# A change to a kernel

A Trainium2 kernel in Tile. Each change is traced through the code before it is run; then its result is given, and at the end why.

## The inputs

From the reference program:

~~~python
kernel_name = 'mk_sandwich_d1_jaxref_r4_da72ca'
_drawn_inputs = setup_inputs
def setup_inputs(seed: int=0):
    np.random.seed(seed)
    _w = jnp.asarray
    def _L0_attn_setup():
        import jax, jax.numpy as jnp
        import numpy as np
        DIM = 256
        DIM_HEAD = 64
        HEADS = DIM // DIM_HEAD
        B, N = (2, 512)
        LN_EPS = 1e-05
        RMS_EPS = 1e-08
        def _rmsnorm(x, gamma):
            d = x.shape[-1]
            norm = jnp.linalg.norm(x, axis=-1, keepdims=True) * d ** (-0.5)
            return x / jnp.maximum(norm, RMS_EPS) * gamma
        def _layernorm(x, gamma, beta):
            mu = jnp.mean(x, axis=-1, keepdims=True)
            var = jnp.var(x, axis=-1, keepdims=True)
            return (x - mu) * jax.lax.rsqrt(var + LN_EPS) * gamma + beta
        key = jax.random.key(seed)
        ks = jax.random.split(key, 8)
        s = DIM ** (-0.5)
        return {'x': jax.random.normal(ks[0], (B, N, DIM), dtype=jnp.float32), 'ln_gamma': jnp.ones((DIM,), jnp.float32), 'ln_beta': jnp.zeros((DIM,), jnp.float32), 'q_gamma': jnp.ones((DIM_HEAD,), jnp.float32), 'k_gamma': jnp.ones((DIM_HEAD,), jnp.float32), 'w_q': jax.random.normal(ks[1], (DIM, DIM), jnp.float32) * s, 'w_k': jax.random.normal(ks[2], (DIM, DIM), jnp.float32) * s, 'w_v': jax.random.normal(ks[3], (DIM, DIM), jnp.float32) * s, 'w_o': jax.random.normal(ks[4], (DIM, DIM), jnp.float32) * s, 'b_o': jnp.zeros((DIM,), jnp.float32)}
    _L0_attn_in = _L0_attn_setup()
    def _L0_ffn_setup():
        import jax, jax.numpy as jnp
        import numpy as np
        B, S, H, E = (2, 2048, 256, 8)
        SCALE = 0.5
        key = jax.random.key(seed)
        k1, k2 = jax.random.split(key)
        x = jax.random.normal(k1, (B, S, H), dtype=jnp.float32)
        gate_w = jax.random.normal(k2, (E, H), dtype=jnp.float32) * 0.02
        coeff = SCALE * (1.0 + 0.05 * jnp.arange(E, dtype=jnp.float32))
        expert_w = coeff[:, None, None] * jnp.eye(H, dtype=jnp.float32)
        return {'x': x, 'gate_w': gate_w, 'expert_w': expert_w}
    _L0_ffn_in = _L0_ffn_setup()
    _d = {'L0_attn_x': _L0_attn_in['x'], 'L0_attn_ln_gamma': _L0_attn_in['ln_gamma'], 'L0_attn_ln_beta': _L0_attn_in['ln_beta'], 'L0_attn_q_gamma': _L0_attn_in['q_gamma'], 'L0_attn_k_gamma': _L0_attn_in['k_gamma'], 'L0_attn_w_q': _L0_attn_in['w_q'], 'L0_attn_w_k': _L0_attn_in['w_k'], 'L0_attn_w_v': _L0_attn_in['w_v'], 'L0_attn_w_o': _L0_attn_in['w_o'], 'L0_attn_b_o': _L0_attn_in['b_o'], 'L0_ffn_gate_w': _L0_ffn_in['gate_w'], 'L0_ffn_expert_w': _L0_ffn_in['expert_w']}
    _x0 = _d['L0_attn_x']
    _d['L0_attn_x'] = jax.random.normal(jax.random.fold_in(jax.random.key(seed), 1), (2, 2048, 256), dtype=_x0.dtype)
    del _x0
    return _d
def setup_inputs(seed=0):
    import zlib
    import numpy as np
    out = dict(_drawn_inputs(seed))
    spreads = {'L0_attn_ln_gamma': (1.0, 0.2),
     'L0_attn_ln_beta': (0.0, 0.1),
     'L0_attn_q_gamma': (1.0, 0.2),
     'L0_attn_k_gamma': (1.0, 0.2),
     'L0_attn_b_o': (0.0, 0.1)}
    factors = {}
    for name, (base, spread) in spreads.items():
        noise = np.random.default_rng([zlib.crc32(name.encode()), seed]).standard_normal(out[name].shape)
        drawn = base * np.exp(spread * noise) if base else spread * noise
        out[name] = jnp.asarray(drawn.astype(out[name].dtype))
    for name, factor in factors.items():
        out[name] = (out[name] * factor).astype(out[name].dtype)
    return out
~~~

## The kernel

This version passes the check below. Parts that the changes do not touch are left out, as marked.

~~~python
from contextlib import ExitStack
from typing import NamedTuple
import concourse.bass as bass
import concourse.tile as tile
from concourse import mybir
from concourse.masks import make_identity, make_upper_triangular
from concourse._compat import with_exitstack
F32 = mybir.dt.float32
I32 = mybir.dt.int32
U32 = mybir.dt.uint32
AF = mybir.ActivationFunctionType
ALU = mybir.AluOpType
# ... lines 13 to 17 left out
def kernel_body(
    ctx: ExitStack,
    tc: tile.TileContext,
    x: bass.AP,
    ln_gamma: bass.AP,
    ln_beta: bass.AP,
    q_gamma: bass.AP,
    k_gamma: bass.AP,
    w_q: bass.AP,
    w_k: bass.AP,
    w_v: bass.AP,
    w_o: bass.AP,
    b_o: bass.AP,
    gate_w: bass.AP,
    expert_w: bass.AP,
    out: bass.AP,
):
    nc = tc.nc
    P = 128
    B, N, D = x.shape
    E = gate_w.shape[0]
    DH = q_gamma.shape[0]
    H = D // DH
    NCH = D // P
    NT = N // P
    NTT = B * NT
    KB = 512
    NKB = N // KB
    QT4 = KB // P
    XG = 4
    HP = P // DH
    const = ctx.enter_context(tc.tile_pool(name="const", bufs=1))
    store = ctx.enter_context(tc.tile_pool(name="store", bufs=1))
# ... lines 51 to 78 left out
    early = ctx.enter_context(ExitStack())
    raw = early.enter_context(tc.tile_pool(name="raw_w", bufs=2))
# ... lines 81 to 88 left out
    half = const.tile([P, 1], F32, tag="half", name="half")
    nc.gpsimd.memset(half, 0.5)
# ... lines 91 to 97 left out
    for r in range(HP):
# ... lines 99 to 113 left out
    nc.gpsimd.tensor_tensor(bound, gmx2, half, ALU.pow)
# ... lines 115 to 120 left out
    def turn_weight(w, pt, dst, copy=nc.vector.tensor_copy):
        for ic in range(NCH):
            for oc in range(NCH):
                nc.tensor.transpose(
                    pt[:, ic * NCH + oc, :], w[:, oc, ic * P : (ic + 1) * P], ident
                )
        copy(dst, pt.rearrange("p (i o) c -> p i (o c)", i=NCH))
    psum_w = early.enter_context(
        tc.tile_pool(name="psum_w", bufs=2, space=bass.MemoryType.PSUM)
    )
    idle = psum_w.tile([P, P], F32, tag="idle", name="idle", bufs=1)
    for _ in range(18):
        nc.tensor.transpose(idle, ident, ident)
    for i, (w, name) in enumerate(((wq_raw, "pt_wq"), (wk_raw, "pt_wk"))):
        pt = psum_w.tile([P, KB // P, P], F32, tag="ps_w", name=name)
        turn_weight(w, pt, wqkT[:, :, i, :], nc.scalar.copy)
    early.close()
    def turn_gate(pt):
        for ic in range(NCH):
            nc.tensor.transpose(
                pt[:, ic, :E], gate_raw[:, ic * P : (ic + 1) * P], ident[:E, :E]
            )
        nc.vector.tensor_copy(gateT, pt[:, :NCH, :E])
    def choose(small, pg, t, pick=None):
# ... lines 145 to 147 left out
        nc.vector.scalar_tensor_tensor(tied, pg, top, eidx, ALU.is_equal, ALU.mult)
        first = small.tile([P, 1], F32, tag="first", name=f"first{t}")
        nc.vector.tensor_reduce(first, tied, AX.X, ALU.min)
        if pick is None:
            pick = small.tile([P, E], F32, tag="pick", name=f"pick{t}")
# ... lines 153 to 159 stand in the diff
        wv_raw = load_raw(raw, w_v, "wv_raw", nc.sync)
        wo_raw = load_raw(raw, w_o, "wo_raw", nc.sync)
        small = path.enter_context(tc.tile_pool(name="small_b", bufs=8))
        kv = path.enter_context(tc.tile_pool(name="kv", bufs=2))
        path.enter_context(
            tc.manual_schedule(
                engines={
                    mybir.EngineType.PE,
                    mybir.EngineType.DVE,
# ... lines 169 to 173 left out
        wk = path.enter_context(tc.tile_pool(name="wk", bufs=2))
        route = path.enter_context(tc.tile_pool(name="route", bufs=1))
        dram = path.enter_context(
            tc.tile_pool(name="dram", bufs=1, space=bass.MemoryType.DRAM)
# ... lines 178 to 180 left out
        before = route.tile([P, P], F32, tag="before", name="before")
# ... lines 182 to 187 left out
        def turn_values():
            turn_weight(wv_raw, four(ps_m("pt_wv")), wvT)
            yield
        def turn_rest():
            nc.gpsimd.tensor_scalar(g_q8, g_q, DH**-0.5, None, ALU.mult)
            yield
            turn_weight(wo_raw, four(ps_m("pt_wo")), woT)
            turn_gate(four(ps_m("pt_gate")))
            yield
        def tables():
            make_upper_triangular(nc, before, 1.0, diag=False)
            nc.gpsimd.memset(allones, 1.0)
            for r, step, per_partition in ((col, 1, 0), (col128, P, 0), (token, P, 1)):
                nc.gpsimd.iota(
                    r,
                    [[step, r.shape[-1]]],
                    base=0,
                    channel_multiplier=per_partition,
# ... lines 206 to 215 stand in the diff
            wait: float = 0.2
            take: str = ""
# ... lines 218 to 223 stand in the diff
        def rsqrt(dst, src, scale, shift, op):
            n = src.shape[-1]
            t = small.tile([P, 2 * H], F32, tag="rs_t", name="rs_t")
            nc.vector.tensor_scalar(t[:, :n], src, scale, shift, ALU.mult, op)
            nc.gpsimd.tensor_tensor(dst, t[:, :n], mhalf[:, :n], ALU.pow)
# ... lines 229 to 235 left out
        def norm(src, name, shift=None):
# ... lines 237 to 239 left out
            if attending:
                rsqrt(rs, mv[:, 1:2], 1.0, LN_EPS, ALU.add)
                nc.gpsimd.tensor_scalar(shift, mv[:, 0:1], rs, -1.0, ALU.mult, ALU.mult)
            else:
# ... lines 244 to 246 left out
                yield then("DVE", 0.4)
# ... lines 248 to 250 left out
        def norm_on_act(dst, src, name):
# ... lines 252 to 255 left out
            sq = wk.tile([P, 2 * D], F32, tag="sq", name=f"sq_{name}", bufs=1)
            nc.scalar.activation(sq[:, :D], dst, AF.Square, bias=less, accum_out=square)
            nc.scalar.activation(sd, square, AF.Sqrt, bias=eps, scale=1.0 / D)
            yield then("DVE", 0.2, give="m")
# ... lines 260 to 265 left out
        class Batch:
            def __init__(self, b):
                self.b = b
                self.QT = [None] * NKB
                self.done = set()
                self.KT = kv.tile([P, NCH, N], F32, tag="KT", name=f"KT{b}")
                self.V = kv.tile([P, NT, D], F32, tag="V", name=f"V{b}")
        def project(bt, t):
            n = f"{bt.b}_{t}"
# ... lines 275 to 285 stand in the diff
                )
            xnT = wk.tile([P, NCH, P], F32, tag="xnT", name=f"xnT_{n}")
            for c in range(NCH):
                nc.scalar.activation(
                    xnT[:, c, :],
                    pt[:, c * P : (c + 1) * P],
# ... lines 292 to 296 left out
            pqk = ps_m(f"pqk{n}")
# ... lines 298 to 305 left out
            pv = ps_m(f"pv{n}")
# ... lines 307 to 312 left out
                    stop=(c == NCH - 1),
                )
            qk = wk.tile([P, 2 * D], F32, tag="qk", name=f"qk_{n}", bufs=4)
            nc.scalar.copy(qk, pqk)
# ... lines 317 to 330 stand in the diff
            )
            yield
            pt = ps_m(f"pt_qk{n}")
            for c in range(2 * NCH):
                nc.tensor.transpose(
                    pt[:, c * P : (c + 1) * P], qk[:, c * P : (c + 1) * P], ident
                )
            cols = bass.ts(t, P)
            qb, j = divmod(t, QT4)
            if bt.QT[qb] is None:
                bt.QT[qb] = kv.tile([P, NCH, KB], F32, tag="QT", name=f"QT{n}", bufs=NKB + 1)
            pt3 = pt.rearrange("p (c n) -> p c n", n=P)
            qt = bt.QT[qb][:, :, bass.ts(j, P)]
# ... lines 344 to 350 left out
            bt.done.add(t)
            yield
        def expert_weights(e):
# ... lines 354 to 357 left out
            turn_weight(w, four(ps_m(f"pt_we{e}")), wt)
            for c in range(NCH):
                own = wt[:, c, c * P : (c + 1) * P]
                nc.vector.tensor_tensor(own, own, ident, ALU.add)
# ... lines 362 to 367 left out
        def more_room():
            for i in range(2):
                acc = wk.tile([P, HP, KB], F32, tag="acc", name=f"rows{i}", bufs=2)
                rows.extend(acc[:, r, i : i + D] for r in range(HP) for i in range(0, KB, D))
            p = wk.tile([P, HP, KB], F32, tag="p", name="spare", bufs=5)
            spare.extend(p[:, r, i : i + D] for r in range(HP) for i in range(0, KB, D))
# ... lines 374 to 380 left out
        def load_experts():
# ... lines 382 to 384 left out
            xg = wk.tile([P, 6, D], F32, tag="rows", name="rows", bufs=1)
            rows.extend(xg[:, i, :] for i in range(6))
            weD = kv.tile([P, NCH, E, D], F32, tag="KT", name="weD")
# ... lines 388 to 403 left out
        def order(gr):
            T, S, n = gr.T, gr.S, gr.name
            ps = ps_m(f"rank{n}")
# ... lines 407 to 411 left out
            def te(name):
                return wk.tile([P, NT, E], F32, tag="te", name=f"{name}{n}", bufs=3)[:, :T, :]
# ... lines 414 to 416 left out
            while k < T:
                more = te(f"upto{k}_")
                nc.vector.tensor_copy(more[:, :k, :], upto[:, :k, :])
                nc.vector.tensor_tensor(
                    more[:, k:, :], upto[:, k:, :], upto[:, : T - k, :], ALU.add
# ... lines 422 to 424 left out
            over = wk.tile([P, E, NT], F32, tag="over", name=f"over{n}", bufs=1)[:, :, :T]
# ... lines 426 to 431 left out
            tiles = small.tile([P, E], F32, tag="tiles", name=f"tiles{n}")
            nc.vector.tensor_reduce(tiles, over, AX.X, ALU.add)
            end = tiles
            k = 1
            while k < E:
                more = small.tile([P, E], F32, tag="tiles", name=f"end{k}_{n}")
                nc.vector.tensor_copy(more[:, :k], end[:, :k])
                nc.vector.tensor_tensor(more[:, k:], end[:, k:], end[:, : E - k], ALU.add)
# ... lines 440 to 445 left out
            nc.vector.tensor_tensor(w, w, rank, ALU.add)
            nc.vector.scalar_tensor_tensor(
                w, start.unsqueeze(1).to_broadcast([P, T, E]), float(P), w, ALU.mult, ALU.add
# ... lines 449 to 451 left out
            nc.vector.tensor_reduce(pos, w, AX.X, ALU.add)
            nc.vector.tensor_copy(gr.pos, pos)
            yield
            sl = wk.tile([P, NT + E, E - 1], F32, tag="over", name=f"sl{n}", bufs=1)[:, :S, :]
# ... lines 456 to 462 left out
            nc.vector.tensor_reduce(exp, sl, AX.X, ALU.add)
            nc.vector.tensor_copy(gr.exp, exp)
            ge = wk.tile([P, NT, NT + E], F32, tag="ge", name=f"ge{n}", bufs=1)[:, :T, : S + 1]
# ... lines 466 to 472 left out
            nc.vector.tensor_reduce(tile_1, ge, AX.X, ALU.add)
            row = small.tile([P, NT], F32, tag="row", name=f"row{n}", bufs=1)[:, :T]
            nc.vector.tensor_scalar(row, tile_1, -float(P), float(P), ALU.mult, ALU.add)
            nc.vector.tensor_tensor(row, row, pos, ALU.add)
            ids = wk.tile([P, NT, NT + E], F32, tag="ids", name=f"ids{n}", bufs=1)[:, :T, :S]
# ... lines 478 to 482 left out
            for t in range(0, T, QT4):
                eq = wk.tile([P, 2 * D], F32, tag="qk", name=f"inrow{n}_{t}", bufs=4)
                inrow.append(eq.rearrange("p (t d) -> p t d", d=P))
                nc.vector.tensor_tensor(
                    inrow[-1],
                    row[:, t : t + QT4].unsqueeze(2).to_broadcast([P, QT4, P]),
                    col.unsqueeze(1).to_broadcast([P, QT4, P]),
# ... lines 490 to 496 stand in the diff
                    ps[:, :S],
                    inrow[t // QT4][:, t % QT4, :],
                    ids[:, t, :],
                    start=(t == 0),
                    stop=(t == T - 1),
                )
# ... lines 503 to 515 stand in the diff
            n = f"{gr.name}{j}"
            assert ring and rows, "a tile of places with no room"
            w, xg = ring.pop(0), rows.pop(0)
            nc.gpsimd.indirect_dma_start(
                out=xg,
                out_offset=None,
                in_=gr.x2n[:, :],
                in_offset=bass.IndirectOffsetOnAxis(ap=gr.src[:, j : j + 1], axis=0),
# ... lines 524 to 528 left out
                engines=[mybir.EngineType.SP],
                min_val=0,
                max_val=E - 1,
            )
            nc.sync.dma_start(
# ... lines 534 to 540 stand in the diff
                nc.tensor.transpose(
                    pt[:, c * P : (c + 1) * P], xg[:, c * P : (c + 1) * P], ident
                )
            yield then("ACT", 0.4)
            xT = wk.tile([P, NCH, P], F32, tag="xT", name=f"xT{n}", bufs=4)
            nc.scalar.copy(xT, pt[:, :D].rearrange("p (c n) -> p c n", n=P))
            rows.append(xg)
            yield later("PE", 0.9, take="mf", give="m")
            pe = ps_m(f"pe{n}")[:, :D]
# ... lines 550 to 553 left out
            ring.append(w)
            f = spare.pop() if spare else None
            own = f is None
            if own:
                f = wk.tile([P, D], F32, tag="fl", name=f"f{n}", bufs=5)
            yield then("ACT", 1.5 if j % 3 == 0 else 0.4, give="x")
            if attending or j % 3:
                nc.scalar.copy(f, pe)
                yield then("DVE", 0.7, give="m")
# ... lines 563 to 565 left out
            yield later("ACT", 0.6)
# ... lines 567 to 570 left out
            yield later("", 0.0, 2.5)
            if not own:
                spare.append(f)
            yield later("", 0.0, give="f")
        free = []
# ... lines 576 to 582 stand in the diff
                    free.extend(qt[:, c, :] for c in range(NCH))
                z = free.pop(0)
            o, x2 = z[:, :D], z[:, D:]
            nc.gpsimd.indirect_dma_start(
                out=o,
                out_offset=None,
                in_=gr.fn[:, :],
                in_offset=bass.IndirectOffsetOnAxis(ap=gr.pos[:, t : t + 1], axis=0),
                bounds_check=gr.S * P - 1,
                oob_is_err=False,
# ... lines 593 to 599 stand in the diff
            )
            tt = gr.first + t
            nc.sync.dma_start(out=out_f[tt * P : (tt + 1) * P, :], in_=o)
            yield later("", 0.0)
        def project_out(tt, j, parts, y, dst=None):
            pys = ps_s(f"py{tt}")
            ends = [(c, r, *p) for c, p in parts for r in range(HP)]
            for c, r, oT, rt in ends:
                rows = slice(r * DH, (r + 1) * DH)
                nc.tensor.matmul(
                    pys[:, r, c * D : (c + 1) * D],
                    oT[rows, bass.ts(j, P)],
                    woT[rows, c, :],
                    start=True,
                    stop=True,
                )
            yield then("DVE", 0.5 * len(ends) + 0.7)
# ... lines 617 to 623 stand in the diff
                    rt[:, r * QT4 + j : r * QT4 + j + 1],
                    y,
                    ALU.mult,
                    ALU.add,
                )
# ... lines 629 to 631 left out
        def first_chunk(tt, j, oT, rt):
            y = wk.tile([P, D], F32, tag="y0", name=f"y0_{tt}", bufs=QT4)
            firsts_of[tt] = yield from project_out(tt, j, [(0, (oT, rt))], bo, y)
            yield later("", 0.0, give="s")
        def tokens(bt, qb, j, oTs, rts, gr):
            tt = bt.b * NT + qb * QT4 + j
            parts = list(enumerate(zip(oTs, rts)))[1 if tt in firsts_of else 0 :]
            if gr:
                y, xr = None, wk.tile([P, D], F32, tag="xr", name=f"xr{tt}")
            else:
                kept = wk.tile([P, HP, KB], F32, tag="p", name=f"kept{tt}", bufs=5)
                x2n, last = kept[:, 0, :D], kept[:, 0, D:]
                y, xr = kept[:, 1, D:], last
            y = yield from project_out(tt, j, parts, firsts_of.get(tt, bo), y)
            nc.sync.dma_start(out=xr, in_=x_f[tt * P : (tt + 1) * P, :])
            if gr:
                away = gr.away[:, tt - gr.first : tt - gr.first + 1]
            else:
                away = small.tile([P, 1], F32, tag="away", name=f"away{tt}")
            scale, _ = yield from norm(y, f"z{tt}", away)
            yield later("DVE", 1.2, give="s")
# ... lines 653 to 659 stand in the diff
            if gr:
                rows = slice((tt - gr.first) * P, (tt - gr.first + 1) * P)
                nc.sync.dma_start(out=gr.x2[rows, :], in_=x2)
                nc.sync.dma_start(out=gr.x2n[rows, :], in_=x2n)
            yield later("PE", 0.3, take="m")
            pt = ps_m(f"pt_f{tt}")
            for c in range(NCH):
                nc.tensor.transpose(
                    pt[:, c * P : (c + 1) * P], x2n[:, c * P : (c + 1) * P], ident
                )
            yield then("ACT", 0.4)
            if gr:
                xT = wk.tile([P, NCH, P], F32, tag="xT", name=f"xT{tt}", bufs=4)
            else:
                xT = kept[:, 1, :D].rearrange("p (c n) -> p c n", n=P)
            nc.scalar.copy(xT, pt[:, :D].rearrange("p (c n) -> p c n", n=P))
            yield later("PE", 0.4, take="m", give="m")
            pg = ps_m(f"pg{tt}")
# ... lines 678 to 685 left out
            yield then("DVE", 0.8)
            pick = choose(small, pg[:, :E], tt, gr and gr.picks[:, tt - gr.first, :])
            yield later("PE", 3.8, take="" if gr else "s", give="m", order=2)
            if gr:
                gr.met += 1
                if gr.met == gr.T:
                    queue.append((now, order(gr)))
                    queue.sort(key=lambda q: q[0])
                return
            f = None
            EB = KB // D
            for e in range(E):
                if e % (HP * EB) == 0:
                    if e:
                        yield then("PE", 3.8, -1.8, take="s", give="s", order=2)
                    pes = ps_s(f"pe{tt}_{e}").rearrange("p r (e d) -> p r e d", d=D)
                    for r in range(HP):
# ... lines 703 to 712 left out
                    yield then("DVE", 2.0 if e == 0 else 2.7)
                z = last
                if (e + 1) % (HP * EB):
                    z = wk.tile([P, D], F32, tag="f", name=f"f{tt}_{e}")
                pe = pes[:, e // EB % HP, e % EB, :]
                if f is None:
                    nc.vector.tensor_scalar(z, pe, pick[:, e : e + 1], None, ALU.mult)
                else:
                    nc.vector.scalar_tensor_tensor(
                        z, pe, pick[:, e : e + 1], f, ALU.mult, ALU.add
                    )
                f = z
            scale, shift = yield from norm(f, f"f{tt}")
            yield later("ACT", 0.6, give="s")
            nc.scalar.activation(f, f, AF.Identity, bias=shift, scale=scale)
            yield later("DVE", 0.5)
            nc.vector.scalar_tensor_tensor(f, f, away, x2, ALU.add, ALU.add)
            nc.sync.dma_start(out=out_f[tt * P : (tt + 1) * P, :], in_=f)
            yield later("", 0.0)
        queue, running = [], []
        def early(g):
            firsts.add(g)
            return g
        firsts, begun = set(), {}
        have = dict(m=3, s=2, x=4, f=4)
        def settle(g, step):
            if step is None or step is running:
                nexts.pop(g, None)
                return
            nexts[g] = step
            for k in step.give:
                have[k] += 1
        nexts = {}
        def advance(g):
            while True:
                step = nexts.get(g) or opening.pop(g, None)
                for k in step.take if step else ():
                    have[k] -= 1
                step = next(g, running)
# ... lines 752 to 758 stand in the diff
                if new[-1] in firsts:
                    advance(new[-1])
            old = running[:]
            running.extend(new)
            due = old + [g for g in new if g not in firsts]
# ... lines 764 to 769 stand in the diff
        def finish():
            nonlocal clock
            ready, clear = {}, {}
            while queue or running:
                best = None
                for rank, g in enumerate(running + [g for _, g in queue]):
                    step = nexts.get(g) or opening.get(g) or Next("", 0.0)
                    if any(have[k] < step.take.count(k) for k in step.take):
# ... lines 778 to 781 left out
                    at = max(ready.get(g, 0.0), since, clear.get(step.engine, 0.0))
                    order = order_of.get(g, 0) if step.order < 0 else step.order
                    key = (at, order, rank)
                    if best is None or key < best[0]:
                        best = key, g, step
                (at, *_), g, step = best
                if g not in running:
                    queue[:] = [q for q in queue if q[1] is not g]
                    running.append(g)
                gates.pop(g, None)
                opening.pop(g, None)
                clock = end = at + step.cost
                clear[step.engine] = end if step.engine else 0.0
                for k in step.take:
                    have[k] -= 1
                step = next(g, running)
                settle(g, step)
                if step is running:
                    running.remove(g)
                else:
                    ready[g] = end + (step.wait if step else 0.0)
        opening, gates, order_of = {}, {}, {}
        clock = 0.0
        def opens(g, step, order, gate=None):
            opening[g], order_of[g] = step, order
            if gate:
                gates[g] = gate
            return g
        batches = [Batch(b) for b in range(B)]
        for t in range(NT):
            queue.append((t, project(batches[0], t)))
        steps = [
            (b, qb, c, kc)
            for b in range(B)
# ... lines 816 to 820 left out
        for name, first, n in (("A", 0, NT), ("B", NT, NT - QT4)):
            groups.append(Group(name, n))
            groups[-1].first = first
        queue.append((NT + NT * NKB + 4, load_experts()))
# ... lines 825 to 831 stand in the diff
        def projected(t):
            return NT + 4 + 3 * t
        for t in range(NT):
# ... lines 835 to 841 stand in the diff
        def ready(i):
            b, qb, c, kc = steps[i]
            return batches[b].done.issuperset({kc, *range(qb * QT4, (qb + 1) * QT4)})
        def scores(i):
            b, qb, c, kc = steps[i]
            bt = batches[b]
            s = ps_s(f"s{i}")
            for r in range(HP):
                rows = slice(r * DH, (r + 1) * DH)
                nc.tensor.matmul(
                    s[:, r, :],
                    bt.KT[rows, c, bass.ts(kc, P)],
                    bt.QT[qb][rows, c, :],
                    start=True,
                    stop=True,
                )
            p = wk.tile([P, HP, KB], F32, tag="p", name=f"p{i}", bufs=5)
# ... lines 859 to 865 stand in the diff
                        sm[:, r * QT4 + j : r * QT4 + j + 1],
                        acc[:, r, bass.ts(j, P)],
                        ones,
                        start=True,
                        stop=True,
                    )
            yield then("DVE", 0.3)
            nc.vector.reciprocal(rt, sm[:, : HP * QT4])
            summed[0], summed[1] = i, clock + 0.2
            yield later("", 0.0)
        def add(i, p):
            nonlocal acc, first
            kc = steps[i][3]
            if kc == 0:
                first = p
            elif kc == 1:
                acc = wk.tile([P, HP, KB], F32, tag="acc", name=f"acc{i}", bufs=2)
                nc.vector.tensor_tensor(acc, first, p, ALU.add)
            else:
                nc.vector.tensor_tensor(acc, acc, p, ALU.add)
        def weigh(i, p):
            nonlocal po
            b, qb, c, kc = steps[i]
            if kc == 0:
                po = psum.tile([P, KB], F32, tag="ps_o", name=f"po{i}", bufs=1)
            for r in range(HP):
                h = c * HP + r
# ... lines 893 to 897 left out
                    stop=(kc == NT - 1),
                )
        summed = [None, 0.0]
        po = acc = first = None
# ... lines 902 to 932 stand in the diff
                    for j in range(QT4):
                        tt = b * NT + qb * QT4 + j
                        w = opens(first_chunk(tt, j, oT, rt), Next("PE", 0.5, take="s"), 0)
                        queue.append((now + 2 + j, w))
                if c == NCH - 1:
# ... lines 938 to 951 stand in the diff
        psum = path.enter_context(
            tc.tile_pool(name="psum_g", bufs=1, space=bass.MemoryType.PSUM)
        )
        raw = path.enter_context(tc.tile_pool(name="raw_g", bufs=2))
        small = path.enter_context(tc.tile_pool(name="small_g", bufs=4))
        gst = path.enter_context(tc.tile_pool(name="gst", bufs=1))
# ... lines 958 to 961 left out
        def ps_s(name):
            return psum.tile([P, KB], F32, tag="ps_s", name=name, bufs=5)
        def ps_t(name):
            return psum.tile([P, KB // P, P], F32, tag="ps_t", name=name, bufs=2)
        def ps_o(name):
            return psum.tile([P, DH], F32, tag="ps_o", name=name, bufs=1)
# ... lines 968 to 984 left out
        with ExitStack() as attn_ctx:
            kv = attn_ctx.enter_context(tc.tile_pool(name="kv", bufs=1))
            wk = attn_ctx.enter_context(tc.tile_pool(name="wk", bufs=2))
            def project(b):
                QT = kv.tile([P, NCH, N], F32, tag="QT", name=f"QT{b}")
                KT = kv.tile([P, NCH, N], F32, tag="KT", name=f"KT{b}")
                V = kv.tile([P, NT, D], F32, tag="V", name=f"V{b}")
                xns, qkns = {}, {}
                def norms(t):
                    n = f"{b}_{t}"
                    x1 = wk.tile([P, D], F32, tag="x1", name=f"x1_{n}")
                    layernorm(x1, x_tile(b * NT + t), f"a{n}")
                    xn = wk.tile([P, D], F32, tag="xn", name=f"xn_{n}")
                    layernorm(xn, x1, f"b{n}")
                    xns[t] = xn
                def products(t):
                    n = f"{b}_{t}"
                    xn = xns.pop(t)
                    pt = ps_t(f"pt_x{n}")
                    for c in range(NCH):
                        nc.tensor.transpose(pt[:, c, :], xn[:, c * P : (c + 1) * P], ident)
                    xnT = wk.tile([P, NCH, P], F32, tag="xnT", name=f"xnT_{n}")
                    for c in range(NCH):
                        nc.scalar.activation(
                            xnT[:, c, :],
                            pt[:, c, :],
# ... lines 1011 to 1014 left out
                    pqk = ps_s(f"pqk{n}")
# ... lines 1016 to 1023 left out
                    pv = ps_s(f"pv{n}")
# ... lines 1025 to 1033 left out
                    sq = wk.tile([P, 2 * D], F32, tag="sq", name=f"sq_{n}", bufs=1)
                    nc.scalar.activation(sq, pqk, AF.Square)
                    ss = small.tile([P, 2 * H], F32, tag="ss", name=f"ss_{n}")
                    nc.vector.tensor_reduce(
                        ss, sq.rearrange("p (g d) -> p g d", d=DH), AX.X, ALU.add
# ... lines 1039 to 1047 left out
                    qkn = wk.tile([P, 2 * D], F32, tag="qkn", name=f"qkn_{n}")
# ... lines 1049 to 1055 left out
                def turns(t):
                    n = f"{b}_{t}"
                    qkn = qkns.pop(t)
                    pt = ps_t(f"pt_qk{n}")
                    for c in range(2 * NCH):
                        nc.tensor.transpose(pt[:, c, :], qkn[:, c * P : (c + 1) * P], ident)
                    cols = bass.ts(t, P)
                    nc.vector.tensor_scalar(
                        QT[:, :, cols], pt[:, :NCH, :], g_q, DH**-0.5, ALU.mult, ALU.mult
                    )
                    nc.scalar.activation(
                        KT[:, :, cols], pt[:, NCH : 2 * NCH, :], AF.Copy, scale=g_k
                    )
                for t in range(NT + 2):
# ... lines 1070 to 1075 left out
                    if b == 0:
                        if t < E:
                            ew_raw[t] = load_raw(raw, expert_w[t], f"g_we_raw{t}")
                        if 0 < t <= E:
                            turn_weight(
                                ew_raw.pop(t - 1), ps_t(f"pt_we{t - 1}"), weT[:, :, t - 1, :]
                            )
                return QT, KT, V
            def attend(b, QT, KT, V):
                osbs = {}
                def scores(qt, h):
                    n = f"{b}_{qt}_{h}"
                    hp, r0 = divmod(h * DH, P)
                    rows = slice(r0, r0 + DH)
                    banks = []
                    mx4 = small.tile([P, NKB], F32, tag="mx4", name=f"mx4_{n}")
                    for c in range(NKB):
                        s = ps_s(f"s{n}_{c}")
                        nc.tensor.matmul(
                            s,
                            QT[rows, hp, bass.ts(qt, P)],
                            KT[rows, hp, bass.ts(c, KB)],
                            start=True,
                            stop=True,
                        )
                        nc.vector.tensor_reduce(mx4[:, c : c + 1], s, AX.X, ALU.max)
                        banks.append(s)
                    nmx = small.tile([P, 1], F32, tag="nmx", name=f"nmx_{n}")
                    nc.vector.tensor_reduce(nmx, mx4, AX.X, ALU.max, negate=True)
                    p = wk.tile([P, N], F32, tag="p", name=f"p_{n}")
                    sum4 = small.tile([P, NKB], F32, tag="sum4", name=f"sum4_{n}")
                    for c in range(NKB):
                        nc.scalar.activation(
                            p[:, bass.ts(c, KB)],
                            banks[c],
                            AF.Exp,
                            bias=nmx,
                            accum_out=sum4[:, c : c + 1],
                        )
                    return p, sum4
                def values(qt, h, p, sum4):
                    n = f"{b}_{qt}_{h}"
                    G = KB // P
                    pT = wk.tile([P, NT, P], F32, tag="pT", name=f"pT_{n}", bufs=1)
# ... lines 1120 to 1130 left out
                    for g in range(NKB):
                        pt = ps_t(f"pt_p{n}_{g}")
                        for j in range(G):
                            nc.tensor.transpose(pt[:, j, :], p[:, bass.ts(g * G + j, P)], ident)
                        if g % 2 == 0:
                            nc.vector.tensor_copy(pT[:, g * G : (g + 1) * G, :], pt)
                        else:
                            nc.scalar.copy(pT[:, g * G : (g + 1) * G, :], pt)
# ... lines 1139 to 1142 left out
                    nc.vector.tensor_reduce(tot, sum4, AX.X, ALU.add)
                    rt = small.tile([P, 1], F32, tag="rt", name=f"rt_{n}")
                    nc.vector.reciprocal(rt, tot)
                    if h == 0:
                        osbs[qt] = wk.tile([P, D], F32, tag="osb", name=f"osb_{b}_{qt}")
                    nc.vector.tensor_scalar(
                        osbs[qt][:, h * DH : (h + 1) * DH], po, rt, None, ALU.mult
                    )
                def project_out(qt):
                    n = f"{b}_{qt}"
                    osb = osbs.pop(qt)
                    pt = ps_t(f"pt_o{n}")
                    for c in range(NCH):
                        nc.tensor.transpose(pt[:, c, :], osb[:, c * P : (c + 1) * P], ident)
                    oT = wk.tile([P, NCH, P], F32, tag="oT", name=f"oT_{n}")
                    nc.scalar.copy(oT, pt[:, :NCH, :])
                    py = ps_s(f"py{n}")
                    for c in range(NCH):
                        nc.tensor.matmul(
                            py[:, :D],
                            oT[:, c, :],
# ... lines 1164 to 1167 left out
                    nc.vector.tensor_tensor(ys[b * NT + qt], py[:, :D], bo, ALU.add)
                units = [(qt, h) for qt in range(NT) for h in range(H)]
                held = scores(*units[0])
                for i, (qt, h) in enumerate(units):
                    ahead = scores(*units[i + 1]) if i + 1 < len(units) else None
                    values(qt, h, *held)
                    held = ahead
# ... lines 1175 to 1177 left out
            for b in range(B):
                attend(b, *project(b))
        ffn = path.enter_context(tc.tile_pool(name="ffn", bufs=3))
        x2s, x2ns, banks, picks, fs = {}, {}, {}, {}, {}
# ... lines 1182 to 1189 left out
        def experts(t):
            pt = ps_t(f"pt_f{t}")
# ... lines 1192 to 1266 left out
def kernel(**inputs):
# ... lines 1268 to 1274 left out
    for name in _INS:
        a = _np.ascontiguousarray(inputs[name])
        arrays[f"in_{name}_dram"] = a
        args.append(nc.dram_tensor(f"in_{name}_dram", a.shape, _mybir.dt.from_np(a.dtype), kind="ExternalInput").ap())
    for i, (shape, dtype) in enumerate(_OUTS):
        dt = _mybir.dt.from_np(_np.dtype(dtype))
        args.append(nc.dram_tensor(f"out_{i}_dram", shape, dt, kind="ExternalOutput").ap())
# ... lines 1282 to 1286 left out
~~~

## The check

Each version is built for the chip and then run in the instruction-level simulator with its race detector on. The run must end, and the outputs must be finite and agree with the reference within bounds. A version can fail by a data race, a semaphore race, a deadlock, NaN or inf, wrong values, a read of memory that it has not written, or a refusal by the build. The simulator fills memory that was never written with NaN and refuses most reads of bytes that still belong to an earlier tile. Tile gives a tile its slot at its first write; tiles of one tag take their slots in the order in which the code first writes them, while other ready work may be reordered; a deadlock over slots is found when the kernel is built.

## Change 1, to the kernel above

~~~diff
--- before.py
+++ after.py
@@ -153,7 +153,8 @@
         nc.vector.tensor_scalar(pick, eidx, first, None, ALU.is_equal)
         return pick
     def bounded_path():
-        psum = path.enter_context(
+        banks = ExitStack()
+        psum = banks.enter_context(
             tc.tile_pool(name="psum_b", bufs=1, space=bass.MemoryType.PSUM)
         )
         raw = path.enter_context(tc.tile_pool(name="raw_b", bufs=2))
@@ -206,10 +207,22 @@
                     allow_small_or_imprecise_dtypes=True,
                 )
             yield
+        other = []
         def ps_m(name):
-            return psum.tile([P, KB], F32, tag="ps_m", name=name, bufs=3)
+            if not attending:
+                return psum.tile([P, KB], F32, tag="ps_m", name=name, bufs=3)
+            if not other:
+                pair = ps_s(name)
+                other.append(pair[:, 1])
+                return pair[:, 0]
+            return other.pop()
+        def ps_1(name):
+            if not attending:
+                return ps_m(name)
+            return psum.tile([P, KB], F32, tag="ps_1", name=name, bufs=1)
         def ps_s(name):
-            return psum.tile([P, HP, KB], F32, tag="ps_s", name=name, bufs=2)
+            bufs = 3 if attending else 2
+            return psum.tile([P, HP, KB], F32, tag="ps_s", name=name, bufs=bufs)
         class Next(NamedTuple):
             engine: str
             cost: float
@@ -218,6 +231,7 @@
             give: str = ""
             later: bool = False
             order: int = -1
+            behind: bool = False
         then = Next
         def later(*args, **kw):
             return Next(*args, later=True, **kw)
@@ -275,11 +289,11 @@
             src = x_tile(bt.b * NT + t)
             mv, rs = moments(src, f"a{n}")
             rsqrt(rs, mv[:, 1:2], 1.0 + LN_EPS, LN_EPS * LN_EPS, ALU.add)
-            yield
+            yield later("DVE", 0.4)
             xn = wk.tile([P, D], F32, tag="xn", name=f"xn_{n}")
             nc.vector.tensor_scalar(xn, src, mv[:, 0:1], rs, ALU.subtract, ALU.mult)
             yield
-            pt = ps_m(f"pt_x{n}")
+            pt = ps_1(f"pt_x{n}")
             for c in range(NCH):
                 nc.tensor.transpose(
                     pt[:, c * P : (c + 1) * P], xn[:, c * P : (c + 1) * P], ident
@@ -317,14 +331,14 @@
             nc.scalar.copy(bt.V[:, t, :], pv[:, :D])
             sq = wk.tile([P, 2 * D], F32, tag="sq", name=f"sq_{n}", bufs=1)
             nc.scalar.activation(sq, qk, AF.Square)
-            yield
+            yield later("DVE", 0.9)
             ss = small.tile([P, 2 * H], F32, tag="ss", name=f"ss_{n}")
             nc.vector.tensor_reduce(
                 ss, sq.rearrange("p (g d) -> p g d", d=DH), AX.X, ALU.add
             )
             rn = small.tile([P, 2 * H], F32, tag="rn", name=f"rn_{n}")
             rsqrt(rn, ss, 1.0 / DH, RMS_EPS * RMS_EPS, ALU.max)
-            yield
+            yield later("DVE", 0.7)
             qk3 = qk.rearrange("p (g d) -> p g d", d=DH)
             nc.vector.tensor_tensor(
                 qk3, qk3, rn.unsqueeze(2).to_broadcast([P, 2 * H, DH]), ALU.mult
@@ -490,7 +504,8 @@
                     ALU.is_equal,
                 )
             yield
-            yield
+            if not wide:
+                yield
             ps = ps_m(f"src{n}")
             for t in range(T):
                 nc.tensor.matmul(
@@ -503,13 +518,13 @@
             nc.vector.tensor_copy(gr.src, ps[:, :S])
             at = now + 1
             for j in range(S):
-                at += 0.34 if at >= len(steps) // PAIR + lead else 1
+                at += 0.34 if at >= len(steps) // 2 + lead else 1
                 g = opens(early(places(gr, j)), Next("POOL", 1.3), 0, lambda: 0.0 if ring and rows else None)
                 queue.append((at, g))
             for t in range(T):
-                at += 0.5 if at >= len(steps) // PAIR + lead else 1
+                at += 0.5 if at >= len(steps) // 2 + lead else 1
                 g = opens(early(collect(gr, t)), Next("POOL", 1.3), 3, lambda: None if gr.left else gr.written)
-                queue.append((at + 4, g))
+                queue.append((at + (8 if wide else 4), g))
             queue.sort(key=lambda q: q[0])
             yield
         def places(gr, j):
@@ -534,7 +549,7 @@
                 out=w, in_=weTd[bass.ds(e, 1)].rearrange("e p c d -> p (e c) d")
             )
             yield later("PE", 0.3, 3.0, take="mx")
-            if attending:
+            if attending and not wide:
                 yield later("PE", 0.3, take="mx", give="mx")
             pt = ps_m(f"pt_g{n}")
             for c in range(NCH):
@@ -576,7 +591,7 @@
         def collect(gr, t):
             n = f"{gr.name}{t}"
             if attending:
-                z = wk.tile([P, 2 * D], F32, tag="fg", name=f"fg{n}")
+                z = wk.tile([P, 2 * D], F32, tag="fg", name=f"fg{n}", bufs=4)
             else:
                 if not free:
                     qt = kv.tile([P, NCH, KB], F32, tag="QT", name=f"fg{n}", bufs=NKB + 1)
@@ -593,7 +608,7 @@
             )
             nc.sync.dma_start(out=x2, in_=gr.x2[t * P : (t + 1) * P, :])
             yield later("DVE", 0.5, 3.0)
-            if attending:
+            if attending and not wide:
                 yield later("DVE", 0.5)
             nc.vector.scalar_tensor_tensor(
                 o, x2, gr.away[:, t : t + 1], o, ALU.add, ALU.add
@@ -617,7 +632,7 @@
             for c, r, oT, rt in ends:
                 z = dst
                 if dst is None or (c, r) != ends[-1][:2]:
-                    z = wk.tile([P, D], F32, tag="y", name=f"y{tt}_{c}_{r}", bufs=3)
+                    z = wk.tile([P, D], F32, tag="y", name=f"y{tt}_{c}_{r}", bufs=2)
                 nc.vector.scalar_tensor_tensor(
                     z,
                     pys[:, r, c * D : (c + 1) * D],
@@ -653,7 +668,7 @@
             x2 = wk.tile([P, D], F32, tag="x2", name=f"x2_{tt}", bufs=4)
             nc.vector.scalar_tensor_tensor(x2, y, scale, xr, ALU.mult, ALU.add)
             scale, shift = yield from norm(x2, f"y{tt}")
-            yield later("ACT", 0.6)
+            yield later("ACT", 0.6, behind=True)
             if gr:
                 x2n = wk.tile([P, D], F32, tag="x2n", name=f"x2n{tt}")
             nc.scalar.activation(x2n, x2, AF.Identity, bias=shift, scale=scale)
@@ -752,7 +767,18 @@
                 settle(g, step)
                 if step is None or step is running or step.later:
                     return step is not running
+        def turn(g):
+            if g in nexts:
+                return 0 if nexts[g].engine == "DVE" else 2
+            if g in opening:
+                return 1 if "s" in opening[g].take else 3 if g in sums else 2
+            return 2
+        sums = set()
+        def behind():
+            for g in [g for g in running if g in nexts and nexts[g].behind]:
+                advance(g)
         def between(now):
+            other.clear()
             new = []
             while queue and queue[0][0] <= now:
                 new.append(queue.pop(0)[1])
@@ -764,6 +790,8 @@
             begun.update((g, now) for g in new)
             if now < NT + 4:
                 due.sort(key=lambda g: max(2 - now + begun[g], -1) % 4)
+            else:
+                due.sort(key=turn)
             for g in due:
                 if not advance(g):
                     running.remove(g)
@@ -825,7 +853,11 @@
         queue.append((2, turn_values()))
         queue.append((3, turn_rest()))
         queue.append((NT + 4, tables()))
-        PAIR = 2
+        AHEAD = NT
+        parts = [range(i, i + 2) for i in range(0, AHEAD, 2)]
+        parts += [range(i, i + 4) for i in range(AHEAD, len(steps), 4)]
+        half = len(steps) // B
+        twice = {*range(half, half + 24), *range(len(steps) - NCH * NT, len(steps))}
         def fetch(g):
             load_x(g, None)
             yield
@@ -835,7 +867,7 @@
             queue.append((projected(t), project(batches[1], t)))
         for g in range(2, NTT // XG):
             last = (g - 1) * XG - 1
-            queue.append((last + 1 if last < NT else projected(last - NT) + 1, fetch(g)))
+            queue.append((last + 1 if last < NT else projected(last - NT) + 4, fetch(g)))
         for e in range(E):
             queue.append((NT + 2 * e, expert_weights(e)))
         queue.sort(key=lambda q: q[0])
@@ -859,7 +891,7 @@
             nc.scalar.activation(p, s, AF.Exp, bias=nbound)
             return p
         def block_sums(i, acc, rt):
-            sm = ps_m(f"sm{i}")
+            sm = ps_1(f"sm{i}")
             for r in range(HP):
                 for j in range(QT4):
                     nc.tensor.matmul(
@@ -902,31 +934,30 @@
         oTs, rts = [], []
         attending = True
         now = lead = 0
-        while not all(ready(i) for i in range(PAIR)):
-            between(now)
-            now += 1
-        held = [scores(i) for i in range(PAIR)]
-        for g in range(len(steps) // PAIR):
-            mine = range(g * PAIR, (g + 1) * PAIR)
-            following = [i + PAIR for i in mine if i + PAIR < len(steps)]
-            while not all(ready(i) for i in following):
+        wide = False
+        for g, mine in enumerate(parts):
+            while not all(ready(i) for i in mine):
                 between(now)
                 now += 1
-            lead = now - g
-            ahead = [scores(i) for i in following]
+            lead = now - mine[0] // 2
+            wide = len(mine) == 4 and mine[0] not in twice
+            held = [scores(i) for i in mine]
+            between(now)
+            now += 2 if wide else 1
             for i, p in zip(mine, held):
                 add(i, p)
-            between(now)
-            now += 1
             for i, p in zip(mine, held):
                 weigh(i, p)
-            held = ahead
+            if wide:
+                behind()
             b, qb, c, kc = steps[mine[-1]]
             if kc == NT - 1:
-                oT = wk.tile([P, KB], F32, tag="oT", name=f"oT{g}", bufs=4)
+                oT = wk.tile([P, KB], F32, tag="oT", name=f"oT{g}", bufs=3)
                 nc.scalar.copy(oT, po)
                 rt = small.tile([P, HP * QT4], F32, tag="rt", name=f"rt{g}")
-                queue.append((now, opens(block_sums(g, acc, rt), Next("PE", 1.0), 0)))
+                w = opens(block_sums(g, acc, rt), Next("PE", 1.0), 0)
+                sums.add(w)
+                queue.append((now, w))
                 oTs.append(oT)
                 rts.append(rt)
                 if b == B - 1 and qb == NKB - 1 and c < NCH - 1:
@@ -938,14 +969,22 @@
                     tt = b * NT + qb * QT4
                     gr = next((g for g in groups if g.first <= tt < g.first + g.T), None)
                     last = gr and tt + QT4 == gr.first + gr.T
-                    gap = 1 if last else 4 if following else 1
+                    gap = 1 if last or g + 1 == len(parts) else 4
                     for j in range(QT4):
                         w = tokens(batches[b], qb, j, oTs, rts, gr)
-                        opens(w, Next("PE", 0.5, take="s"), 0, lambda: summed[1] if summed[0] == len(steps) // PAIR - 1 else None)
+                        opens(w, Next("PE", 0.5, take="s"), 0, lambda: summed[1] if summed[0] == len(parts) - 1 else None)
                         queue.append((now + 1 + gap * j, w))
                     oTs, rts = [], []
                 queue.sort(key=lambda q: q[0])
+            if len(mine) == 4 and not wide:
+                between(now)
+                now += 1
         attending = False
+        banks.close()
+        banks = path.enter_context(ExitStack())
+        psum = banks.enter_context(
+            tc.tile_pool(name="psum_t", bufs=1, space=bass.MemoryType.PSUM)
+        )
         more_room()
         finish()
     def general_path():
~~~

### Trace

**Step 1. The hunks in order.**
- `psum_b` moves from `path` to its own stack, `banks`.
- `ps_m` while attending hands out halves of a `ps_s` pair. `ps_1` is a new one-bank tag. `ps_s` gets 3 slots while attending.
- `Next` gains `behind`. Bare yields in `project` become `later`. `pt_x` and `sm` use `ps_1`.
- `order`, `places` and `collect` drop a yield when `wide`. The collect delay becomes 8, and `fg` gets 4 slots.
- Tag `y` goes 3 to 2, and `oT` goes 4 to 3.
- `turn`, `sums`, `behind()` and `other.clear()` are new.
- `fetch` moves to `projected(...) + 4`. `PAIR` is replaced by `parts` and `twice`.
- The main loop is rewritten. After it `psum_b` closes and `psum_t` opens.

**Step 2. PSUM space.** A [P, 512] fp32 tile is 2 KiB, one bank. Attending: `ps_s` 3 x 2 = 6, `ps_1` 1, `ps_o` 1, total 8. Tail: `ps_m` 3, `ps_s` 2 x 2 = 4, total 7. The Trainium skill gives 8 banks per partition. No tag `ps_m` arises in `psum_b`, provided no hidden line calls `ps_m` before `attending = True`. The printed calls sit in generators that first advance afterwards.

**Step 3. Two halves in one tile.** Can a `start=True` in `pair[:, 1]` clear bits of a group in `pair[:, 0]`? `first_mm` clears one 2 KiB bank, and the halves are different banks. `four(...)` and `[:, :D]` receive a [P, 512] view, the same shape as before.

**Step 4. Can a leftover half deadlock?** The bad order is `ps_m` (A0), three `ps_s` tiles, then `ps_m` (A1). With A's slot still held while A1's write lies later on PE, the third tile could deadlock if the other two slots did not come free either. `scores` runs outside `between`, and `other.clear()` heads each `between`, so no half crosses a scores run. Inside, `turn` gives openings that take "s" rank 1 and `ps_m` users rank 2. Rank 0 steps at DVE (xn, rsqrt, qk3, x2, collect) show no `ps_m` before their next stop. Tiles from `project` do pair up: pqk and pv when no half is left over, and pt_qk with another's tile. No such order is found.

**Step 5. Four scores over three slots.** s0, s1 and s2 take the slots. s3 waits for exp of s0, which is already emitted on ACT. `p` has 5 slots: 4 are held, and each is read by `add` and `weigh` before the next part's scores. Before part 8, `first` has already been consumed at kc 1. 256 steps give 8 pairs and 60 fours, and 16 steps per block divide evenly, so `mine[-1]` meets kc = 15.

**Step 6. Tag `y` with two slots.** A token ends `project_out` holding one y until x2 is computed. A new token's chain z0, z1 needs both slots. The attending branch of `norm` prints no yield, so the holder stops at `later("DVE", 1.2)`. In the next `between` it has rank 0, and the new token's opening has rank 1. x2 therefore comes first on DVE. Could two tokens start in one `between`? With gap 4, starts at N+1, N+5 fall in different two-tick parts. Apart from the last part, whose tokens stay for `finish`, gap 1 occurs after steps 127 and 223. The following parts, 128 to 151 and 224 to 255, are in `twice`, with one tick per `between`. Each start is alone. `first_chunk` uses one y and then `y0`, inside one segment.

**Step 7. Tag `oT` with three slots.** A0 and A1 are read by tokens at N+1, N+5, N+9 and N+13. B0 takes slot three. B1 needs A0's slot after the eighth part, whose `between` is at N+14, so the token of N+13 has already emitted its matmuls. Non-wide parts put B1 at about N+16. Order holds.

**Step 8. QT rotation.** Five slots serve eight tiles. Batch 1's fourth QT takes batch 0's qb 2 slot, last read at step 95. With S advances before the QT write, readiness of kc 15 makes lead at least about 9 + S. The part of steps 92 to 95 starts at about 46 + 9 + S = 55 + S. The write from `projected(12)` = 56 comes at 56 + S or later. Scores go before `between`, so the reads precede it. Wide parts only delay the write.

**Step 9. x fetch.** `project` reads src at T and in its second advance, now up to two ticks later plus rounding. `fetch` at +4 follows both. The group is needed about 15 ticks after its predecessor's last tile, so its load is emitted in time.

**Step 10. Collect against places.** In wide mode, advances fall at 0, 2, 4 and 6, the last writing `fn`. A collect at the last place + 1 + 8 follows. Could `wide` be false for group A at the append? Its last token starts at N+4, meets at about N+9, and `order` begins at N+10. With at least two stops printed before src, it reaches that code at N+12 at the earliest, where step 152 is wide. Group B lies in `twice`, where the old delays apply. `fg`: in wide mode, two live plus two new is four.

**Step 11. `ring` depth.** `assert ring and rows` is tested per new place. In wide mode two start per `between`, before older ones return theirs, so up to six w may be out. `rows` needs four of at least six. The filling of `ring` is left out, so this stays open.

**Step 12. Closing `psum_b`.** Does any generator hold a PSUM tile over a stop? Printed segments cross only `then`, which `advance` runs through: pys, sm, pt, pe, pg. The rank tile of `order` is partly hidden. `po` is copied to `oT` beforehand. `other` is not consulted once `attending` is false.

**Step 13. Names and gates.** `half` becomes an int inside `bounded_path`, and printed uses of the tile are outside it. `summed[0] == len(parts) - 1` matches `block_sums(g, ...)`. The final `between(now)` runs it, and tokens queued at `now + 1` stay for `finish`. `behind()` advances only to the next `later("PE")`, so its ignored return is harmless.

**Step 14. SBUF.** `fg` +4096, `y` -1024, `oT` -2048 gives +1024 bytes per partition. The total cannot be formed.

**Step 15. Weighing.** No certain fault was found. The riskiest new access is the second y slot, closed by `return 0 if nexts[g].engine == "DVE" else 2` together with `twice`. The residual risks are the ring assertion, the space, and a slot deadlock over hidden yields. The forecast is a pass.

Verdict before the run: it passes the check (chance of passing: 75 in 100).

### Result

The version passed the check. It also gave the right result on a Trainium2 chip.

## Why change 1 passed

A near version deadlocked:

~~~text
DeadlockException: Deadlock detected!
Tile weD_3698 (needed by I-3699, InstDMACopy from kernel.py::403) is waiting for a slot of tag 'KT' of pool 'kv' (bufs=2); all of that tag's slots are held by KT0_212, KT1_214.
Tile oT15_1651 (needed by I-1652, InstTensorCopy from kernel.py::956) is waiting for a slot of tag 'oT' of pool 'wk' (bufs=2); all of that tag's slots are held by oT11_1321, oT7_1085.
Tile s51_1669 (needed by I-1670, InstMatmult from kernel.py::883) is waiting for a slot of tag 'ps_s' of pool 'psum_b' (bufs=3); all of that tag's slots are held by s48_1654, s49_1659, s50_1664.
[cut]
~~~

From that version to this one:

~~~diff
--- before.py
+++ after.py
@@ -633,5 +633,5 @@
                 z = dst
                 if dst is None or (c, r) != ends[-1][:2]:
-                    z = wk.tile([P, D], F32, tag="y", name=f"y{tt}_{c}_{r}", bufs=3)
+                    z = wk.tile([P, D], F32, tag="y", name=f"y{tt}_{c}_{r}", bufs=2)
                 nc.vector.scalar_tensor_tensor(
                     z,
@@ -953,5 +953,5 @@
             b, qb, c, kc = steps[mine[-1]]
             if kc == NT - 1:
-                oT = wk.tile([P, KB], F32, tag="oT", name=f"oT{g}", bufs=2)
+                oT = wk.tile([P, KB], F32, tag="oT", name=f"oT{g}", bufs=3)
                 nc.scalar.copy(oT, po)
                 rt = small.tile([P, HP * QT4], F32, tag="rt", name=f"rt{g}")
~~~

The narrowest place is tag `oT`, cut from 4 slots to 3. With N the tick after a block row's last part, its tokens start at N+1, N+5, N+9 and N+13 where the gap is 4, and each reads both chunk tiles.

In wide parts `between` runs at N, N+2 and so on. The next row's first `oT` is written after four parts. By then `between(N+6)` has run, so only two tokens have emitted their matmuls. That tile therefore needs a third slot. The second comes after `between(N+14)`, when the fourth token has read the oldest pair. Hence `bufs=3` suffices.

The near version had `bufs=2`. Its message shows exactly this: `oT15` waits while `oT7` and `oT11` hold both slots. `s51` waits behind `s48`, `s49` and `s50`. The likely cycle is that their Exp activations follow the blocked copy on ScalarE, while the remaining tokens' matmuls follow `s51` on TensorE. `weD` is likely downstream.

The deciding rule, that a slot is reused only after its earlier tile's readers, comes from Tile's allocation as the message shows it. The reader order comes from the code.

The trace in hindsight. Step 7 decided it. Its count, `B0 takes slot three` and B1 after the between at N+14, recounts correctly, and the near version's message confirms that the third slot is needed. 

Step 6 is a separate matter: the near version had three `y` slots, so only the pass supports two there. It leaned on the left-out body of `norm`.

Steps 4, 8, 10 and 12 rested partly on left-out stops, and step 11's `up to six w` is an estimate. The pass settles the doubts about the `ring` assertion, SBUF space and slot cycles for this build. The correct chip result adds only that the run there gave right values.

To carry over. When a change cuts a tag's slots and alters how many ticks a loop part spans, count at each new tile's write which readers of the oldest tile have already been emitted, using the start ticks of those readers.
